# A change to a kernel

A Trainium2 kernel in Tile for eight cores. Each change is traced through the code before it is run; then its result is given, and at the end why.

## The inputs

From the reference program:

~~~python
kernel_name = 'mk_prb_d1_jaxref_r8_678f8f'
_drawn_inputs = setup_float32
def setup_float32(seed: int=0):
    np.random.seed(seed)
    _w = jnp.asarray
    def _L0_attn_setup():
        import jax, jax.numpy as jnp
        import numpy as np
        B, T, H = (4, 512, 256)
        G_EPS = 0.5
        LN_EPS = 1e-05
        INIT_STD = 0.02
        def _g_log(x):
            return jnp.where(x >= 0, jnp.log(jax.nn.relu(x) + G_EPS), -jax.nn.softplus(-x))
        key = jax.random.key(0)
        ks = jax.random.split(key, 4)
        return {'hidden_states': jax.random.normal(ks[0], (B, T, H), jnp.float32), 'W_z': jax.random.normal(ks[1], (H, H), jnp.float32) * INIT_STD, 'b_z': jnp.zeros((H,), jnp.float32), 'W_h': jax.random.normal(ks[2], (H, H), jnp.float32) * INIT_STD, 'b_h': jnp.zeros((H,), jnp.float32), 'ln_w': jnp.ones((H,), jnp.float32), 'ln_b': jnp.zeros((H,), jnp.float32), 'h0': jax.random.normal(ks[3], (H,), jnp.float32) * INIT_STD}
    _L0_attn_in = _L0_attn_setup()
    def _L0_ffn_setup():
        import jax, jax.numpy as jnp
        import numpy as np
        NUM_EXPERTS = 8
        TOP_K = 2
        HIDDEN = 256
        FFN = 704
        BATCH, SEQ = (2, 128)
        key = jax.random.key(0)
        ks = jax.random.split(key, 5)
        scale = 0.02
        hidden_states = jax.random.normal(ks[0], (BATCH, SEQ, HIDDEN), dtype=jnp.float32)
        w_gate = jax.random.normal(ks[1], (NUM_EXPERTS, HIDDEN), dtype=jnp.float32) * scale
        w1 = jax.random.normal(ks[2], (NUM_EXPERTS, FFN, HIDDEN), dtype=jnp.float32) * scale
        w2 = jax.random.normal(ks[3], (NUM_EXPERTS, HIDDEN, FFN), dtype=jnp.float32) * scale
        w3 = jax.random.normal(ks[4], (NUM_EXPERTS, FFN, HIDDEN), dtype=jnp.float32) * scale
        return {'hidden_states': hidden_states, 'w_gate': w_gate, 'w1': w1, 'w2': w2, 'w3': w3}
    _L0_ffn_in = _L0_ffn_setup()
    _d = {'L0_attn_hidden_states': _L0_attn_in['hidden_states'], 'L0_attn_W_z': _L0_attn_in['W_z'], 'L0_attn_b_z': _L0_attn_in['b_z'], 'L0_attn_W_h': _L0_attn_in['W_h'], 'L0_attn_b_h': _L0_attn_in['b_h'], 'L0_attn_ln_w': _L0_attn_in['ln_w'], 'L0_attn_ln_b': _L0_attn_in['ln_b'], 'L0_attn_h0': _L0_attn_in['h0'], 'L0_ffn_w_gate': _L0_ffn_in['w_gate'], 'L0_ffn_w1': _L0_ffn_in['w1'], 'L0_ffn_w2': _L0_ffn_in['w2'], 'L0_ffn_w3': _L0_ffn_in['w3']}
    _x0 = _d['L0_attn_hidden_states']
    _d['L0_attn_hidden_states'] = jax.random.normal(jax.random.fold_in(jax.random.key(0), 1), (2, 1024, 256), dtype=_x0.dtype)
    del _x0
    return _d
def setup_float32(seed=0):
    import zlib
    import numpy as np
    out = dict(_drawn_inputs(seed))
    spreads = {'L0_attn_b_z': (0.0, 1.18),
     'L0_attn_b_h': (0.0, 0.939),
     'L0_attn_ln_w': (1.0, 0.2),
     'L0_attn_ln_b': (0.0, 0.389)}
    factors = {'L0_attn_h0': 64.0,
     'L0_ffn_w_gate': 6.286,
     'L0_ffn_w1': 5.52,
     'L0_ffn_w2': 5.451,
     'L0_ffn_w3': 5.452,
     'L0_attn_W_h': 6.592}
    for name, (base, spread) in spreads.items():
        noise = np.random.default_rng([zlib.crc32(name.encode()), seed]).standard_normal(out[name].shape)
        drawn = base * np.exp(spread * noise) if base else spread * noise
        out[name] = jnp.asarray(drawn.astype(out[name].dtype))
    for name, factor in factors.items():
        out[name] = (out[name] * factor).astype(out[name].dtype)
    return out
def setup_inputs():
    return {k: jnp.asarray(v).astype(jnp.bfloat16) for k, v in setup_float32(0).items()}
~~~

## The kernel

This version passes the check below.

~~~python
import numpy as np
import concourse.bass as bass
from concourse import mybir
from contextlib import ExitStack
G = [list(range(8))]
C = 96
NTOT = 2 * 1025 * 256
BF = mybir.dt.bfloat16
F32 = mybir.dt.float32
U32 = mybir.dt.uint32
A = mybir.AluOpType
AF = mybir.ActivationFunctionType
AX = mybir.AxisListType
ET = mybir.EngineType
LNEXP = "natural_log_exp_and_others"
SILU = "silu_and_others"
def input_shard_spec():
    return {"L0_attn_hidden_states": (("core_a",), ("core_b", "hbm"), None)}
def kernel(tc, ins, outs):
    nc = tc.nc
    V, S, PE, GP, SY = nc.vector, nc.scalar, nc.tensor, nc.gpsimd, nc.sync
    x = ins["L0_attn_hidden_states"]
    out = outs[0]
    with ExitStack() as ctx:
        wk = ctx.enter_context(tc.sbuf_pool(name="wk", bufs=1))
        gp = ctx.enter_context(tc.sbuf_pool(name="gp", bufs=4))
        ps_l = ctx.enter_context(tc.psum_pool(name="ps_l", bufs=1))
        ps_b = ctx.enter_context(tc.psum_pool(name="ps_b", bufs=7))
        ctx.enter_context(tc.manual_schedule())
        def T(shape, dt, name):
            return wk.tile(shape, dt, name=name)
        def pb(shape, dt=F32):
            return ps_b.tile(shape, dt, name="pb")
        xt = T([128, 2, 256], BF, "xt")
        S.dma_start(out=xt[:], in_=x[0].rearrange("(n p) d -> p n d", p=128))
        S.preload_act_table_set(LNEXP)
        pid = SY.partition_id()
        w1, w2, w3 = ins["L0_ffn_w1"], ins["L0_ffn_w2"], ins["L0_ffn_w3"]
        mine = lambda w: w[bass.ds(pid, 1), :, :].rearrange("a r c -> (a r) c")
        wa = T([128, 2, 2, 704], BF, "wa")
        wb = T([128, 6, 256], BF, "wb")
        SY.dma_start_transpose(out=wa[:, :, 0, :], in_=mine(w3))
        SY.dma_start_transpose(out=wa[:, :, 1, :], in_=mine(w1))
        SY.dma_start_transpose(out=wb[:, 0:5, :], in_=mine(w2)[:, 0:640])
        w2r = T([128, 2, 64], BF, "w2r")
        SY.dma_start(out=w2r[:], in_=mine(w2)[:, 640:704].rearrange("(h p) f -> p h f", p=128))
        wg = T([128, 256], BF, "wg")
        brow = T([128, 2, 256], BF, "brow")
        epsc = T([128, 1], F32, "epsc")
        onesb = T([128, 256], BF, "onesb")
        V.memset(onesb[:], 1.0)
        V.memset(wg[:], 0.0)
        V.memset(brow[:], 0.0)
        V.memset(epsc[:], 1e-5)
        S.dma_start(out=wg[0:8, :], in_=ins["L0_ffn_w_gate"][:, :])
        wz = T([128, 2, 256], BF, "wz")
        wh = T([128, 2, 256], BF, "wh")
        S.dma_start(out=wz[:], in_=ins["L0_attn_W_z"][:, :].rearrange("(h p) d -> p h d", p=128))
        S.dma_start(out=brow[0:1, 0, :], in_=ins["L0_attn_b_z"][:].unsqueeze(0))
        S.dma_start(out=wh[:], in_=ins["L0_attn_W_h"][:, :].rearrange("(h p) d -> p h d", p=128))
        S.dma_start(out=brow[0:1, 1, :], in_=ins["L0_attn_b_h"][:].unsqueeze(0))
        h0 = T([128, 2], BF, "h0")
        SY.dma_start(out=h0[:], in_=ins["L0_attn_h0"][:].rearrange("(h p) -> p h", p=128))
        tab = np.full((8, 9), -1e30, np.float32)
        tab[:, 8] = 0.0
        for r in range(8):
            for q in range(8):
                if q // 4 == r // 4 and q < r:
                    tab[r, q] = 0.0
        table = nc.inline_tensor(tab, name="carry_mask")
        cmask = T([128, 9], F32, "cmask")
        SY.dma_start(out=cmask[:], in_=table[bass.ds(pid, 1), :].to_broadcast([128, 9]))
        lnw = T([128, 256], BF, "lnw")
        lnb = T([128, 256], BF, "lnb")
        SY.dma_start(out=lnw[:], in_=ins["L0_attn_ln_w"][:].unsqueeze(0).to_broadcast([128, 256]))
        SY.dma_start(out=lnb[:], in_=ins["L0_attn_ln_b"][:].unsqueeze(0).to_broadcast([128, 256]))
        onesf = T([128, 256], F32, "onesf")
        onesn = T([128, 128], F32, "onesn")
        ident = T([128, 128], BF, "ident")
        identf = T([128, 128], F32, "identf")
        triSf = T([128, 128], F32, "triSf")
        triS = T([128, 128], BF, "triS")
        iot = T([128, C, 8], BF, "iot")
        iota8 = T([128, 8], F32, "iota8")
        GP.affine_select(out=ident[:], in_=onesb[:, 0:128], pattern=[[-1, 128]], compare_op=A.is_equal, fill=0.0, base=0, channel_multiplier=1)
        GP.affine_select(out=triS[:], in_=onesb[:, 0:128], pattern=[[1, 128]], compare_op=A.is_gt, fill=0.0, base=0, channel_multiplier=-1)
        GP.iota(out=iota8[:], pattern=[[1, 8]], base=0, channel_multiplier=0, allow_small_or_imprecise_dtypes=True)
        GP.iota(out=iot[:], pattern=[[1, C], [0, 8]], base=1, channel_multiplier=0, allow_small_or_imprecise_dtypes=True)
        GP.memset(onesf[:], 1.0)
        GP.affine_select(out=triSf[:], in_=onesf[:, 0:128], pattern=[[1, 128]], compare_op=A.is_gt, fill=0.0, base=0, channel_multiplier=-1)
        GP.tensor_copy(identf[:], ident[:])
        GP.memset(onesn[:], 1.0 / NTOT)
        gt = T([128, 6, 2, 3, 128], BF, "gt")
        GP.memset(gt[0:64, 5], 0.0)
        GP.memset(wb[0:64, 5, :], 0.0)
        def warm(k):
            p = pb([128, 256])
            for _ in range(k):
                PE.matmul(p[:], lhsT=onesb[:, 0:128], rhs=onesb[:], start=True, stop=True)
        warm(10)
        st = T([128, 2, 6], F32, "st")
        mv = T([128, 2, 2], F32, "mv")
        for n in range(2):
            V.bn_stats(out=st[:, n, :], in_=xt[:, n, :])
        for n in range(2):
            V.bn_aggr(out=mv[:, n, :], in_=st[:, n, :])
        rstd = T([128, 2], F32, "rstd")
        pxT = pb([128, 2, 256], BF)
        for n in range(2):
            for dk in range(2):
                PE.transpose(pxT[:, dk, n * 128 : (n + 1) * 128], xt[:, n, dk * 128 : (dk + 1) * 128], ident[:])
        xT = T([128, 2, 256], BF, "xT")
        S.copy(xT[:], pxT[:])
        S.activation(rstd[:], mv[:, :, 1], AF.Ln, bias=epsc[:])
        S.activation(rstd[:], rstd[:], AF.Exp, scale=-0.5)
        pg_ = pb([128, 2, 128], BF)
        for dk in range(2):
            PE.transpose(pg_[:, dk, :], wg[:, dk * 128 : (dk + 1) * 128], ident[:])
        warm(2)
        wgT = T([128, 2, 8], BF, "wgT")
        V.tensor_copy(wgT[:], pg_[:, :, 0:8])
        lg = pb([128, 3, 8])
        for dk in range(2):
            PE.matmul(lg[:, 2, :], lhsT=onesb[:, 0:128], rhs=wgT[:, dk, :], start=dk == 0, stop=dk == 1)
        for n in range(2):
            for dk in range(2):
                PE.matmul(lg[:, n, :], lhsT=xT[:, dk, n * 128 : (n + 1) * 128], rhs=wgT[:, dk, :], start=dk == 0, stop=dk == 1)
        gs = T([128, 8], F32, "gs")
        xn = T([128, 2, 256], BF, "xn")
        V.tensor_copy(gs[:], lg[:, 2, :])
        for n in range(2):
            V.tensor_scalar(out=xn[:, n, :], in0=xt[:, n, :], scalar1=mv[:, n, 0:1], scalar2=rstd[:, n : n + 1], op0=A.subtract, op1=A.mult)
        def transpose4(src, name):
            p = pb([128, 2, 256], BF)
            for h in range(2):
                for dk in range(2):
                    PE.transpose(p[:, dk, h * 128 : (h + 1) * 128], src[:, h, dk * 128 : (dk + 1) * 128], ident[:])
            t = T([128, 2, 256], BF, name)
            S.copy(t[:], p[:])
            return t
        wzT = transpose4(wz, "wzT")
        warm(1)
        kz = pb([128, 2, 256])
        kh = pb([128, 2, 256])
        pxt = pb([128, 2, 256], BF)
        for n in range(2):
            for dk in range(2):
                PE.transpose(pxt[:, dk, n * 128 : (n + 1) * 128], xn[:, n, dk * 128 : (dk + 1) * 128], ident[:])
        xnT = T([128, 2, 256], BF, "xnT")
        S.copy(xnT[:], pxt[:])
        whT = transpose4(wh, "whT")
        lo_ = T([128, 2, 8], F32, "logits")
        t8 = T([128, 2, 8], F32, "t8")
        ix = T([128, 2, 8], U32, "ix")
        ixf = T([128, 2, 2], F32, "ixf")
        m0 = T([128, 2, 8], F32, "m0")
        m1 = T([128, 2, 8], F32, "m1")
        mask = T([128, 2, 8], BF, "mask")
        dl = T([128, 2, 8], F32, "dl")
        for n in range(2):
            V.scalar_tensor_tensor(out=lo_[:, n, :], in0=gs[:], scalar=mv[:, n, 0:1], in1=lg[:, n, :], op0=A.mult, op1=A.subtract, reverse1=True)
        for n in range(2):
            V.max(out=t8[:, n, :], in_=lo_[:, n, :])
        for n in range(2):
            V.max_index(out=ix[:, n, :], in_max=t8[:, n, :], in_values=lo_[:, n, :])
        V.tensor_copy(ixf[:], ix[:, :, 0:2])
        i8b = iota8[:].unsqueeze(1).to_broadcast([128, 2, 8])
        V.tensor_tensor(out=m0[:], in0=i8b, in1=ixf[:, :, 0:1].to_broadcast([128, 2, 8]), op=A.is_equal)
        V.tensor_tensor(out=m1[:], in0=i8b, in1=ixf[:, :, 1:2].to_broadcast([128, 2, 8]), op=A.is_equal)
        V.tensor_tensor(out=mask[:], in0=m0[:], in1=m1[:], op=A.add)
        for n in range(2):
            V.tensor_scalar(out=dl[:, n, :], in0=lo_[:, n, :], scalar1=t8[:, n, 0:1], scalar2=rstd[:, n : n + 1], op0=A.subtract, op1=A.mult)
        ex = T([128, 2, 8], F32, "ex")
        S.activation(ex[:], dl[:], AF.Exp)
        exm = T([128, 2, 8], F32, "exm")
        den = T([128, 2], F32, "den")
        rden = T([128, 2], F32, "rden")
        wt = T([128, 2, 8], BF, "wt")
        def proj(k, wT, i):
            for h in range(2):
                for dk in range(2):
                    PE.matmul(k[:, h, :], lhsT=wT[:, dk, h * 128 : (h + 1) * 128], rhs=xnT[:, dk, :], start=h == 0 and dk == 0, stop=False, skip_group_check=True)
                PE.matmul(k[:, h, :], lhsT=brow[:, i, h * 128 : (h + 1) * 128], rhs=onesb[:], start=False, stop=True, skip_group_check=True)
        proj(kz, wzT, 0)
        pos = pb([128, 2, 8])
        PE.matmul(pos[:, 0, :], lhsT=triS[:], rhs=mask[:, 0, :], start=True, stop=True)
        PE.matmul(pos[:, 1, :], lhsT=onesb[:, 0:128], rhs=mask[:, 0, :], start=True, stop=False)
        PE.matmul(pos[:, 1, :], lhsT=triS[:], rhs=mask[:, 1, :], start=False, stop=True)
        pm = T([128, 2, 8], BF, "pm")
        V.scalar_tensor_tensor(out=pm[:], in0=pos[:], scalar=1.0, in1=mask[:], op0=A.add, op1=A.mult)
        proj(kh, whT, 1)
        kzf = kz[:].rearrange("p h t -> p (h t)")
        khf = kh[:].rearrange("p h t -> p (h t)")
        P = T([128, 2, C, 8], BF, "P")
        for n in range(2):
            V.tensor_tensor(out=P[:, n, :, :], in0=iot[:], in1=pm[:, n, :].unsqueeze(1).to_broadcast([128, C, 8]), op=A.is_equal)
        wr = T([128, 2, 128], BF, "wr")
        xnf = T([128, 2, 256], F32, "xnf")
        for n in range(2):
            GP.tensor_scalar(out=xnf[:, n, :], in0=xt[:, n, :], scalar1=mv[:, n, 0:1], scalar2=rstd[:, n : n + 1], op0=A.subtract, op1=A.mult)
        for wi in range(2):
            GP.tensor_copy(wr[:, :, wi * 64 : wi * 64 + 64], wa[:, :, wi, 640:704])
        l = T([128, 512], F32, "l")
        xm = T([128, 512], F32, "xm")
        rl = T([128, 512], F32, "rl")
        l2 = T([128, 512], F32, "l2")
        gv = T([128, 512], F32, "gv")
        sp = T([128, 2, 256], F32, "sp")
        S.activation(l[:], kzf, AF.Abs)
        S.activation(l[:], l[:], AF.Exp, scale=-1.0)
        S.activation(l[:], l[:], AF.Ln, bias=1.0)
        V.tensor_tensor(out=exm[:], in0=ex[:], in1=mask[:], op=A.mult)
        V.tensor_scalar(out=xm[:], in0=khf, scalar1=0.0, scalar2=None, op0=A.min)
        S.activation(rl[:], khf, AF.Relu)
        S.activation(l2[:], xm[:], AF.Exp)
        S.activation(rl[:], rl[:], AF.Ln, bias=1.0, scale=2.0)
        S.activation(l2[:], l2[:], AF.Ln, bias=1.0)
        GP.tensor_tensor(out=gv[:], in0=rl[:], in1=xm[:], op=A.add)
        V.tensor_reduce(out=den[:], in_=exm[:], axis=AX.X, op=A.add)
        V.scalar_tensor_tensor(out=sp[:].rearrange("p h t -> p (h t)"), in0=kzf, scalar=0.0, in1=l[:], op0=A.max, op1=A.add)
        V.reciprocal(rden[:], den[:])
        V.tensor_tensor(out=wt[:], in0=exm[:], in1=rden[:].unsqueeze(2).to_broadcast([128, 2, 8]), op=A.mult)
        xg = T([128, 8, 2, C], BF, "xg")
        rx = T([128, 8, 2, C], BF, "rx")
        pgs = {}
        for n in range(2):
            for c in range(2):
                for dk in range(2):
                    if n == 0:
                        pgs[c, dk] = pb([128, C // 2, 8])
                    PE.matmul(pgs[c, dk][:], lhsT=xn[:, n, dk * 128 : (dk + 1) * 128], rhs=P[:, n, c * (C // 2) : (c + 1) * (C // 2), :], start=n == 0, stop=n == 1)
        Bx = pb([128, 2, 256])
        proj(Bx, wzT, 0)
        PE.matmul(Bx[:, 0, :], lhsT=triSf[:], rhs=sp[:, 0, :], start=False, stop=True, skip_group_check=True)
        PE.matmul(Bx[:, 1, :], lhsT=onesf[:, 0:128], rhs=sp[:, 0, :], start=False, stop=False, skip_group_check=True)
        PE.matmul(Bx[:, 1, :], lhsT=triSf[:], rhs=sp[:, 1, :], start=False, stop=True, skip_group_check=True)
        warm(16)
        for c in range(2):
            for dk in range(2):
                V.tensor_copy(xg[:, :, dk, c * (C // 2) : (c + 1) * (C // 2)].rearrange("p e s -> p s e"), pgs[c, dk][:])
        with tc.collective(replica_groups=G, shared_outs=[rx[:]], sems=1) as cc:
            i = cc.remote_dma_broadcast_einops(rx[:], xg[:], remote_sem=cc.sems[0], rearrange="R p S k f -> S p R k f")
            cc.wait_inc(cc.sems[0], i, acquire=[rx[:]])
        GP.tensor_tensor(out=gv[:, 256:512], in0=gv[:, 256:512], in1=l2[:, 256:512], op=A.subtract)
        g0 = T([128, 4, 2], F32, "g0")
        V.tensor_scalar(out=g0[:, 0, :], in0=h0[:], scalar1=0.0, scalar2=None, op0=A.min)
        V.tensor_scalar(out=g0[:, 1, :], in0=h0[:], scalar1=0.0, scalar2=None, op0=A.max)
        S.activation(g0[:, 2, :], g0[:, 0, :], AF.Exp)
        S.activation(g0[:, 2, :], g0[:, 2, :], AF.Ln, bias=1.0)
        S.activation(g0[:, 1, :], g0[:, 1, :], AF.Ln, bias=1.0, scale=2.0)
        PT = T([C, 2, 8, 128], BF, "PT")
        Pw = T([128, 2, 8, C], BF, "Pw")
        def weigh(n):
            GP.tensor_tensor(out=Pw[:, n, :, :].rearrange("p e s -> p s e"), in0=P[:, n, :, :], in1=wt[:, n, :].unsqueeze(1).to_broadcast([128, C, 8]), op=A.mult)
        def ptrans(n, eng):
            p = pb([C, 8, 128], BF)
            for e in range(8):
                PE.transpose(p[:, e, :], Pw[:, n, e, :], ident[:])
            eng(PT[:, n, :, :], p[:])
        pw2 = pb([64, 256], BF)
        for h in range(2):
            PE.transpose(pw2[:, h * 128 : (h + 1) * 128], w2r[:, h, :], ident[:])
        S.copy(wb[64:128, 5, :], pw2[:])
        M = T([128, 2, 257], F32, "M")
        V.memset(M[:, :, 0:1], -1e30)
        dd = T([128, 2, 2, 256], F32, "dd")
        Ss = T([128, 2, 256], F32, "Ss")
        ag = T([128, 9, 2, 2], F32, "ag")
        le = T([128, 2, 2], F32, "le")
        V.memset(ag[:, 8, :, 1], 1.0)
        u = T([128, 2, 256], F32, "u")
        V.tensor_tensor(out=u[:, 0, :], in0=Bx[:, 0, :], in1=gv[:, 0:256], op=A.add)
        V.tensor_tensor(out=u[:, 0, :], in0=u[:, 0, :], in1=l2[:, 0:256], op=A.subtract)
        for h in range(2):
            if h == 1:
                V.tensor_tensor(out=u[:, 1, :], in0=Bx[:, 1, :], in1=gv[:, 256:512], op=A.add)
            V.tensor_tensor_scan(out=M[:, h, 1:257], data0=u[:, h, :], data1=u[:, h, :], initial=-1e30, op0=A.max, op1=A.max)
            GP.tensor_tensor(out=dd[:, h, 0, :], in0=M[:, h, 0:256], in1=M[:, h, 1:257], op=A.subtract)
        for h in range(2):
            V.tensor_tensor(out=dd[:, h, 1, :], in0=u[:, h, :], in1=M[:, h, 1:257], op=A.subtract)
        R = T([128, 2, 256], F32, "R")
        ys = T([C, 8, 256], BF, "ys")
        def g1p(g, j):
            ps = []
            for p, wi in ((0, 1), (1, 0)):
                if j == 5 and p == 1:
                    break
                pp = pb([128, 3, 128])
                for dk in range(2):
                    w = wa[:, dk, wi, j * 128 : (j + 1) * 128] if j < 5 else wr[:, dk, :]
                    PE.matmul(pp[:, :, 0:C], lhsT=w, rhs=rx[:, 4 * g : 4 * g + 3, dk, :], start=dk == 0, stop=dk == 1, skip_group_check=True)
                    PE.matmul(pp[:, :, C:128], lhsT=w, rhs=rx[:, 4 * g + 3, dk, :].rearrange("p (t s) -> p t s", t=3), start=False, stop=dk == 1, skip_group_check=True)
                ps.append(pp)
            o = 64 if j == 5 else 0
            p1 = ps[0][o:128]
            p3 = ps[1][:] if j < 5 else ps[0][0:64]
            return p1, p3, o, g, j
        def g1v(p1, p3, o, g, j):
            s1 = gp.tile([128, 3, 128], BF, name="s1")
            S.activation(s1[o:128], p1, AF.Silu)
            V.tensor_tensor(out=gt[o:128, j, g, :, :], in0=s1[o:128], in1=p3, op=A.mult)
        def g2p(g, t):
            py = pb([128, 256])
            for c in range(6):
                PE.matmul(py[:], lhsT=gt[:, c, g, t, :], rhs=wb[:, c, :], start=c == 0, stop=c == 5)
            return py
        def g2v(py, g, t, eng):
            eng(ys[:, 4 * g + t, :], py[0:C])
            eng(ys[32 * t : 32 * t + 32, 4 * g + 3, :], py[C:128])
        for h in range(2):
            S.activation(dd[:, h, :, :], dd[:, h, :, :], AF.Exp)
        S.preload_act_table_set(SILU)
        for h in range(2):
            V.tensor_tensor_scan(out=Ss[:, h, :], data0=dd[:, h, 0, :], data1=dd[:, h, 1, :], initial=0.0, op0=A.mult, op1=A.add)
            if h == 0:
                V.tensor_copy(le[:, :, 0], M[:, :, 256])
        V.tensor_copy(le[:, :, 1], Ss[:, :, 255])
        V.tensor_tensor(out=R[:], in0=kz[:], in1=sp[:], op=A.subtract)
        V.tensor_tensor(out=R[:], in0=R[:], in1=Bx[:], op=A.subtract)
        GP.tensor_tensor(out=g0[:, 0, :], in0=g0[:, 0, :], in1=g0[:, 2, :], op=A.subtract)
        GP.tensor_tensor(out=g0[:, 0, :], in0=g0[:, 0, :], in1=g0[:, 1, :], op=A.add)
        GP.tensor_copy(ag[:, 8, :, 0], g0[:, 0, :])
        with tc.collective(replica_groups=G, shared_outs=[ag[:, 0:8]], sems=1) as cc:
            i = cc.remote_dma_broadcast_einops(ag[:, 0:8], le[:], remote_sem=cc.sems[0], repeat="R p h f -> S p R h f")
            cc.wait_inc(cc.sems[0], i, acquire=[ag[:, 0:8]])
        for j in range(3):
            g1v(*g1p(0, j))
        cM = T([128, 2, 9], F32, "cM")
        mc = T([128, 2], F32, "mc")
        Sc = T([128, 2], F32, "Sc")
        Mn = T([128, 2, 256], F32, "Mn")
        ea = T([128, 2, 256], F32, "ea")
        eb = T([128, 2, 256], F32, "eb")
        V.tensor_tensor(out=cM[:], in0=ag[:, :, :, 0].rearrange("p r h -> p h r"), in1=cmask[:].unsqueeze(1).to_broadcast([128, 2, 9]), op=A.add)
        V.tensor_reduce(out=mc[:], in_=cM[:], axis=AX.X, op=A.max)
        for h in range(2):
            V.tensor_scalar(out=Mn[:, h, :], in0=M[:, h, 1:257], scalar1=mc[:, h : h + 1], scalar2=None, op0=A.max)
            GP.tensor_tensor(out=ea[:, h, :], in0=M[:, h, 1:257], in1=Mn[:, h, :], op=A.subtract)
        V.tensor_tensor(out=cM[:], in0=cM[:], in1=mc[:].unsqueeze(2).to_broadcast([128, 2, 9]), op=A.subtract)
        for j in range(3, 6):
            g1v(*g1p(0, j))
        S.preload_act_table_set(LNEXP)
        sl = T([128, 2], F32, "sl")
        sg = T([128, 9, 2], F32, "sg")
        sq0 = T([128, 2], F32, "sq0")
        sln = T([128, 2], F32, "sln")
        S.activation(cM[:], cM[:], AF.Exp)
        V.tensor_tensor(out=cM[:], in0=cM[:], in1=ag[:, :, :, 1].rearrange("p r h -> p h r"), op=A.mult)
        V.tensor_reduce(out=Sc[:], in_=cM[:], axis=AX.X, op=A.add)
        for h in range(2):
            GP.tensor_tensor(out=R[:, h, :], in0=Mn[:, h, :], in1=R[:, h, :], op=A.add)
            S.activation(ea[:, h, :], ea[:, h, :], AF.Exp)
            S.activation(eb[:, h, :], Mn[:, h, :], AF.Exp, scale=-1.0, bias=mc[:, h : h + 1])
            V.tensor_tensor(out=Ss[:, h, :], in0=Ss[:, h, :], in1=ea[:, h, :], op=A.mult)
            V.scalar_tensor_tensor(out=Ss[:, h, :], in0=eb[:, h, :], scalar=Sc[:, h : h + 1], in1=Ss[:, h, :], op0=A.mult, op1=A.add)
        for h in range(2):
            S.activation(Ss[:, h, :], Ss[:, h, :], AF.Ln)
            V.scalar_tensor_tensor(out=Ss[:, h, :], in0=Ss[:, h, :], scalar=1.0, in1=R[:, h, :], op0=A.mult, op1=A.add, accum_out=sln[:, h : h + 1])
        lhT = ps_l.tile([128, 2, 256], F32, name="lhT")
        lhf = lhT[:].rearrange("p n f -> p (n f)")
        q = [g2p(0, 0), g2p(0, 1), g2p(0, 2)]
        weigh(0)
        for t in range(3):
            g2v(q[t], 0, t, V.tensor_copy)
        V.tensor_reduce(out=sg[:, 8, 0:1], in_=g0[:, 0, :], axis=AX.X, op=A.add)
        V.tensor_tensor(out=sq0[:], in0=g0[:, 0, :], in1=g0[:, 0, :], op=A.mult)
        V.tensor_reduce(out=sg[:, 8, 1:2], in_=sq0[:], axis=AX.X, op=A.add)
        V.tensor_scalar(out=sg[:, 8, :], in0=sg[:, 8, :], scalar1=2.0, scalar2=None, op0=A.mult)
        b0 = g1p(1, 0)
        for h in range(2):
            for n in range(2):
                PE.matmul(lhT[:, n, h * 128 : (h + 1) * 128], lhsT=Ss[:, h, n * 128 : (n + 1) * 128], rhs=identf[:], start=h == 0 and n == 0, stop=True, skip_group_check=True)
        b1 = g1p(1, 1)
        junk = T([128, 512], F32, "junk")
        S.activation(junk[:], lhf, AF.Square, accum_out=sl[:, 1:2])
        V.tensor_reduce(out=sl[:, 0:1], in_=sln[:], axis=AX.X, op=A.add)
        with tc.collective(replica_groups=G, shared_outs=[sg[:, 0:8, :]], sems=1) as cc:
            i = cc.remote_dma_broadcast_einops(sg[:, 0:8, :], sl[:], remote_sem=cc.sems[0], repeat="R p f -> S p R f")
            cc.wait_inc(cc.sems[0], i, acquire=[sg[:, 0:8, :]])
        S.preload_act_table_set(SILU)
        weigh(1)
        pre = T([128, 2, 256], F32, "pre")
        for n in range(2):
            GP.tensor_tensor(out=pre[:, n, :], in0=xt[:, n, :], in1=lnb[:], op=A.add)
        g1v(*b0)
        g1v(*b1)
        for j in range(2, 6):
            g1v(*g1p(1, j))
        S.preload_act_table_set(LNEXP)
        ss = T([128, 2], F32, "ss")
        V.tensor_reduce(out=ss[:], in_=sg[:].rearrange("p r f -> p f r"), axis=AX.X, op=A.add)
        ptrans(0, V.tensor_copy)
        pst = pb([128, 2])
        PE.matmul(pst[:], lhsT=onesn[:], rhs=ss[:], start=True, stop=True)
        q = [g2p(1, 0), g2p(1, 1), g2p(1, 2)]
        ry = T([C, 8, 256], BF, "ry")
        mm = T([128, 2], F32, "mm")
        V.tensor_copy(mm[:], pst[:])
        vv = T([128, 2], F32, "vv")
        V.scalar_tensor_tensor(out=vv[:, 0:1], in0=mm[:, 0:1], scalar=mm[:, 0:1], in1=mm[:, 1:2], op0=A.mult, op1=A.subtract)
        S.activation(vv[:, 0:1], vv[:, 0:1], AF.Ln, scale=-float(NTOT) / (NTOT - 1))
        S.activation(vv[:, 0:1], vv[:, 0:1], AF.Exp, scale=-0.5)
        g2v(q[0], 1, 0, V.tensor_copy)
        V.scalar_tensor_tensor(out=vv[:, 1:2], in0=mm[:, 0:1], scalar=-1.0, in1=vv[:, 0:1], op0=A.mult, op1=A.mult)
        hs = T([128, 2, 256], F32, "hs")
        st2 = T([128, 2, 6], F32, "st2")
        mv2 = T([128, 2, 2], F32, "mv2")
        rs2 = T([128, 2], F32, "rs2")
        for n in range(2):
            S.activation(hs[:, n, :], lhT[:, n, :], AF.Exp, bias=vv[:, 1:2], scale=vv[:, 0:1])
        g2v(q[1], 1, 1, V.tensor_copy)
        g2v(q[2], 1, 2, S.copy)
        ptrans(1, S.copy)
        warm(14)
        for n in range(2):
            V.tensor_tensor(out=hs[:, n, :], in0=hs[:, n, :], in1=xnf[:, n, :], op=A.add)
            V.bn_stats(out=st2[:, n, :], in_=hs[:, n, :])
            V.bn_aggr(out=mv2[:, n, :], in_=st2[:, n, :])
        with tc.collective(replica_groups=G, shared_outs=[ry[:]], sems=1) as cc:
            i = cc.remote_dma_broadcast_einops(ry[:], ys[:], remote_sem=cc.sems[0], rearrange="R p S f -> S p R f")
            cc.wait_inc(cc.sems[0], i, acquire=[ry[:]])
        for n in range(2):
            S.activation(rs2[:, n : n + 1], mv2[:, n, 1:2], AF.Ln, bias=epsc[:])
            S.activation(rs2[:, n : n + 1], rs2[:, n : n + 1], AF.Exp, scale=-0.5)
        for n in range(2):
            V.scalar_tensor_tensor(out=hs[:, n, :], in0=hs[:, n, :], scalar=mv2[:, n, 0:1], in1=lnw[:], op0=A.subtract, op1=A.mult)
        for n in range(2):
            V.scalar_tensor_tensor(out=pre[:, n, :], in0=hs[:, n, :], scalar=rs2[:, n : n + 1], in1=pre[:, n, :], op0=A.mult, op1=A.add)
        ob = T([128, 2, 256], BF, "ob")
        ov = out[:, :, :].rearrange("b t d -> (b t) d").rearrange("(r n p) d -> p r n d", n=2, p=128)
        fin = [T([128, 8, 256], BF, f"fin{n}") for n in range(2)]
        with tc.collective(replica_groups=G, shared_outs=[f[:] for f in fin], sems=4) as cc:
            incs = []
            for n in range(2):
                pf = pb([128, 256])
                for e in range(8):
                    PE.matmul(pf[:], lhsT=PT[:, n, e, :], rhs=ry[:, e, :], start=e == 0, stop=e == 7)
                V.tensor_tensor(out=ob[:, n, :], in0=pre[:, n, :], in1=pf[:], op=A.add)
                for q in range(2):
                    w = slice(q * 64, q * 64 + 64)
                    incs.append(cc.remote_dma_broadcast_einops(fin[n][w], ob[w, n, :], remote_sem=cc.sems[2 * n + q], repeat="R p f -> S p R f"))
            for k in range(4):
                cc.wait_inc(cc.sems[k], incs[k], acquire=[fin[k // 2][(k % 2) * 64 : (k % 2) * 64 + 64]])
        for k in range(4):
            n, w = k // 2, slice((k % 2) * 64, (k % 2) * 64 + 64)
            (S if k % 2 else SY).dma_start(out=ov[w, :, n, :], in_=fin[n][w])
~~~

## The check

Each version is built for the chip and then run in the instruction-level simulator with its race detector on. The run must end, and the outputs must be finite and agree with the reference within bounds. A version can fail by a data race, a semaphore race, a deadlock, NaN or inf, wrong values, a read of memory that it has not written, or a refusal by the build. The simulator fills memory that was never written with NaN and refuses most reads of bytes that still belong to an earlier tile. Tile gives a tile its slot at its first write; tiles of one tag take their slots in the order in which the code first writes them, while other ready work may be reordered; a deadlock over slots is found when the kernel is built.

## Change 1, to the kernel above

~~~diff
--- before.py
+++ after.py
@@ -12,6 +12,7 @@
 AF = mybir.ActivationFunctionType
 AX = mybir.AxisListType
 ET = mybir.EngineType
+ENGS = mybir.ALL_ENGINES
 LNEXP = "natural_log_exp_and_others"
 SILU = "silu_and_others"
 def input_shard_spec():
@@ -234,6 +235,9 @@
         PE.matmul(Bx[:, 0, :], lhsT=triSf[:], rhs=sp[:, 0, :], start=False, stop=True, skip_group_check=True)
         PE.matmul(Bx[:, 1, :], lhsT=onesf[:, 0:128], rhs=sp[:, 0, :], start=False, stop=False, skip_group_check=True)
         PE.matmul(Bx[:, 1, :], lhsT=triSf[:], rhs=sp[:, 1, :], start=False, stop=True, skip_group_check=True)
+        cnt = pb([128, 8])
+        for n in range(2):
+            PE.matmul(cnt[:], lhsT=onesb[:, 0:128], rhs=mask[:, n, :], start=n == 0, stop=n == 1)
         warm(16)
         for c in range(2):
             for dk in range(2):
@@ -278,6 +282,12 @@
             GP.tensor_tensor(out=dd[:, h, 0, :], in0=M[:, h, 0:256], in1=M[:, h, 1:257], op=A.subtract)
         for h in range(2):
             V.tensor_tensor(out=dd[:, h, 1, :], in0=u[:, h, :], in1=M[:, h, 1:257], op=A.subtract)
+        cmax = T([128, 1], F32, "cmax")
+        flag = T([128, 1], mybir.dt.int32, "flag")
+        wov = T([128, 8, 2], F32, "wov")
+        V.tensor_reduce(out=cmax[:], in_=cnt[:], axis=AX.X, op=A.max)
+        V.scalar_tensor_tensor(out=wov[:].rearrange("p e n -> p n e"), in0=pm[:], scalar=C + 0.5, in1=wt[:], op0=A.is_gt, op1=A.mult)
+        V.tensor_scalar(out=flag[:], in0=cmax[:], scalar1=C + 0.5, scalar2=None, op0=A.is_gt)
         R = T([128, 2, 256], F32, "R")
         ys = T([C, 8, 256], BF, "ys")
         def g1p(g, j):
@@ -323,6 +333,9 @@
         with tc.collective(replica_groups=G, shared_outs=[ag[:, 0:8]], sems=1) as cc:
             i = cc.remote_dma_broadcast_einops(ag[:, 0:8], le[:], remote_sem=cc.sems[0], repeat="R p h f -> S p R h f")
             cc.wait_inc(cc.sems[0], i, acquire=[ag[:, 0:8]])
+        pre = T([128, 2, 256], F32, "pre")
+        for n in range(2):
+            GP.tensor_tensor(out=pre[:, n, :], in0=xt[:, n, :], in1=lnb[:], op=A.add)
         for j in range(3):
             g1v(*g1p(0, j))
         cM = T([128, 2, 9], F32, "cM")
@@ -356,9 +369,53 @@
         for h in range(2):
             S.activation(Ss[:, h, :], Ss[:, h, :], AF.Ln)
             V.scalar_tensor_tensor(out=Ss[:, h, :], in0=Ss[:, h, :], scalar=1.0, in1=R[:, h, :], op0=A.mult, op1=A.add, accum_out=sln[:, h : h + 1])
+        q = [g2p(0, 0), g2p(0, 1), g2p(0, 2)]
+        fn = {k: T([128, 6, 256], BF, f"fn{k}") for k in (1, 3)}
+        fn2 = T([128, 2, 704], BF, "fn2")
+        fT = T([128, 6, 6, 128], BF, "fT")
+        fs = T([128, 2, 256], BF, "fs")
+        fg = T([128, 6, 256], BF, "fg")
+        fy = T([128, 256], F32, "fy")
+        wsh = T([128, 7, 2], F32, "wsh")
+        p = pb([128, 6, 128], BF)
+        pu = pb([128, 2, 256])
+        ovf = nc.values_load(flag[0:1, 0:1], engines=ENGS, min_val=0, max_val=1)
+        with tc.If(ovf > 0):
+            S.preload_act_table_set(SILU)
+            with tc.For_i(0, 8, 1) as e:
+                for k, w in ((1, w1), (3, w3)):
+                    SY.dma_start(out=fn[k][:, 0:5, :], in_=w[bass.ds(e, 1), 0:640, :].rearrange("a (j p) d -> p (a j) d", p=128))
+                    SY.dma_start(out=fn[k][0:64, 5, :], in_=w[bass.ds(e, 1), 640:704, :].rearrange("a p d -> p (a d)"))
+                SY.dma_start(out=fn2[:], in_=w2[bass.ds(e, 1), :, :].rearrange("a (h p) f -> p (a h) f", p=128))
+                for j in range(6):
+                    z = 128 if j < 5 else 64
+                    f = slice(j * 128, j * 128 + z)
+                    for h in range(2):
+                        PE.transpose(p[:, h, 0:z], fn[1][0:z, j, h * 128 : (h + 1) * 128], ident[0:z, 0:z])
+                        PE.transpose(p[:, 2 + h, 0:z], fn[3][0:z, j, h * 128 : (h + 1) * 128], ident[0:z, 0:z])
+                        PE.transpose(p[0:z, 4 + h, :], fn2[:, h, f], ident[:])
+                    if j < 5:
+                        S.copy(fT[:, j], p[:])
+                    else:
+                        S.copy(fT[:, j, 0:4, 0:z], p[:, 0:4, 0:z])
+                        S.copy(fT[0:z, j, 4:6, :], p[0:z, 4:6, :])
+                    for k in range(2):
+                        for dk in range(2):
+                            PE.matmul(pu[0:z, k, :], lhsT=fT[:, j, 2 * k + dk, 0:z], rhs=xnT[:, dk, :], start=k == 0 and dk == 0, stop=dk == 1, skip_group_check=True)
+                    S.activation(fs[0:z, 0, :], pu[0:z, 0, :], AF.Silu)
+                    S.copy(fs[0:z, 1, :], pu[0:z, 1, :])
+                    GP.tensor_tensor(out=fg[0:z, j, :], in0=fs[0:z, 0, :], in1=fs[0:z, 1, :], op=A.mult)
+                for n in range(2):
+                    for j in range(6):
+                        z = 128 if j < 5 else 64
+                        PE.matmul(pu[:, n, :], lhsT=fg[0:z, j, n * 128 : (n + 1) * 128], rhs=fT[0:z, j, 4:6, :], start=j == 0, stop=j == 5)
+                    S.activation(fy[:], pu[:, n, :], AF.Copy, scale=wov[:, 0, n : n + 1])
+                    GP.tensor_tensor(out=pre[:, n, :], in0=fy[:], in1=pre[:, n, :], op=A.add)
+                GP.tensor_copy(wsh[:], wov[:, 1:8, :])
+                GP.tensor_copy(wov[:, 0:7, :], wsh[:])
+            S.preload_act_table_set(LNEXP)
         lhT = ps_l.tile([128, 2, 256], F32, name="lhT")
         lhf = lhT[:].rearrange("p n f -> p (n f)")
-        q = [g2p(0, 0), g2p(0, 1), g2p(0, 2)]
         weigh(0)
         for t in range(3):
             g2v(q[t], 0, t, V.tensor_copy)
@@ -366,10 +423,10 @@
         V.tensor_tensor(out=sq0[:], in0=g0[:, 0, :], in1=g0[:, 0, :], op=A.mult)
         V.tensor_reduce(out=sg[:, 8, 1:2], in_=sq0[:], axis=AX.X, op=A.add)
         V.tensor_scalar(out=sg[:, 8, :], in0=sg[:, 8, :], scalar1=2.0, scalar2=None, op0=A.mult)
-        b0 = g1p(1, 0)
         for h in range(2):
             for n in range(2):
                 PE.matmul(lhT[:, n, h * 128 : (h + 1) * 128], lhsT=Ss[:, h, n * 128 : (n + 1) * 128], rhs=identf[:], start=h == 0 and n == 0, stop=True, skip_group_check=True)
+        b0 = g1p(1, 0)
         b1 = g1p(1, 1)
         junk = T([128, 512], F32, "junk")
         S.activation(junk[:], lhf, AF.Square, accum_out=sl[:, 1:2])
@@ -379,9 +436,6 @@
             cc.wait_inc(cc.sems[0], i, acquire=[sg[:, 0:8, :]])
         S.preload_act_table_set(SILU)
         weigh(1)
-        pre = T([128, 2, 256], F32, "pre")
-        for n in range(2):
-            GP.tensor_tensor(out=pre[:, n, :], in0=xt[:, n, :], in1=lnb[:], op=A.add)
         g1v(*b0)
         g1v(*b1)
         for j in range(2, 6):
~~~

### Trace

**Step 1. The diff, hunk by hunk.**
- New name `ENGS`.
- New PSUM tile `cnt`, tag `pb`, two matmuls over `mask`, before `warm(16)`.
- New SBUF tiles `cmax`, `flag` (int32) and `wov` [128,8,2], written by three Vector operations.
- `pre` and its two GP additions move up, after the `ag` collective.
- The `q` matmuls move up. New tiles `fn1`, `fn3`, `fn2`, `fT`, `fs`, `fg`, `fy`, `wsh`; two `pb` tiles `p` and `pu`; a register load, an `If`, and a `For_i` of 8 trips.
- `b0 = g1p(1, 0)` moves behind the `lhT` matmuls.
- The old `pre` block is removed.

**Step 2. Slots of `pb` around `cnt`.** There are seven slots. When `cnt` is first written, `kz` is live (read later by `R`), the four `pgs` are live, `Bx` is live, and `cnt` makes seven. `kh` was last read by `xm` and `rl`, both printed earlier. `warm(16)` needs an eighth slot. Is that a cycle? Its slot can come from `pgs[0, 0]`, released by `V.tensor_copy(xg[...], pgs[c, dk][:])`. That copy waits only for the `pgs` matmuls, which precede `warm` on PE, and for earlier Vector work (`wt`, `rden`, `exm`), whose inputs come from ScalarE and earlier matmuls. Nothing on that path waits for `warm`. PE stalls briefly and proceeds. The release is printed after the allocation, but Vector is a separate queue. The cost is time.

**Step 3. After `warm`.** `pw2` takes a slot freed by another `xg` copy. `cnt` is released by `V.tensor_reduce(out=cmax[:], in_=cnt[:], ...)`, which is issued before the first `g1p`. Before it Vector waits for `Bx`, `gv` and `l2`, none behind a new `pb` tile. `kz` and `Bx` are released by the two `R` operations. The `g1p(0, j)` calls hold two tiles at a time. No circular wait is found.

**Step 4. Values of `cnt`, `flag` and `wov`.** `cnt` sums `mask` over 128 partitions and two trips, n=0 with start and n=1 with stop, so every partition holds the count per expert, at most 256, exact in fp32. It has its own bank. `pm` holds position plus one, at most 256, which bf16 holds exactly. `C + 0.5` is 96.5, so a pair is in `wov` exactly when no slot 1..96 in `iot` matches it. Shapes agree: `pm` and `wt` are [128,2,8], and the view of `wov` is `p n e`, [128,2,8]. `flag` becomes 0 or 1 in int32, within `min_val=0, max_val=1`. Vector reads one PSUM tensor in the reduce and SBUF elsewhere.

**Step 5. The moved `pre`.** It reads `xt` and `lnb`, both loaded by DMAs near the start. It is written whole for n=0 and n=1 before the loop adds to it and before the final Vector operation reads it. No read under that name precedes the new write. The removed block held no explicit wait.

**Step 6. The moved `q`.** `g2p(0, t)` reads `gt[:, c, 0, t, :]` for c = 0..5, all written by `g1v(*g1p(0, j))` for j up to 5 (the lower half of chunk 5 by a memset). `wb` is complete too. Three tiles stay live across the branch; with `p` and `pu` that is five of seven. After the branch, `g2v` frees the three, then `b0` and `b1` take four. It fits.

**Step 7. Path of the skipped branch.** Each core loads its own `flag`; no collective stands inside the `If`, so cores may disagree without losing a signal. Skipped, the branch leaves `pre` as `xt + lnb`, and nothing after reads `fn`, `fT`, `fg`, `fy` or `wsh`. The table set on entry is `LNEXP`; the taken branch loads `SILU` and ends with `LNEXP`, so `S.activation` afterwards finds its functions on both paths.

**Step 8. Body of the loop, if taken.** Trip j=0: z=128; six transposes fill `p` [128,6,128] bf16, 1536 bytes of one bank. `S.copy(fT[:, j], p[:])` copies all of it. j=3 is the same. j=5: z=64; only `[:, 0:4, 0:64]` and `[0:64, 4:6, :]` are written and copied, and the later reads are exactly `fT[:, 5, 2k+dk, 0:64]` and `fT[0:64, 5, 4:6, :]`. `fn[k][0:64, 5]` is loaded by its own DMA. No unwritten byte is read.

**Step 9. Accumulation in `pu`.** The start at k=0, dk=0 clears the bank's bits in the quadrants written; k=1 then overwrites at dk=0 and adds at dk=1, which the Trainium skill's PSUM page states for disjoint columns. In the down projection, n=1 starts and clears bits, but n=0 is finished, and bits, not data, are cleared. The ScalarE read of `pu[:, 0, :]` and PE's write to the same bank are ordered by Tile's bank tracking.

**Step 10. Arithmetic of the loop.** k=0 is `w1` through Silu and k=1 is `w3`, as in `g1v`. `fg` is [ffn, token] and gives token rows against w2 transposed. The scale is `wov[:, 0, n]`; the shift through `wsh` moves expert e+1 to index 0, trip 0 to trip 7, with index 7 left stale but not needed again. GP touches only SBUF. The back edge is a full barrier, so reusing single buffers is ordered.

**Step 11. Build questions.** The DRAM views merge `a` of size 1 into `(a j)` or `(a d)`, where strides would not chain for a larger `a`; a size-one dimension has no step to respect. Whether `mybir.ALL_ENGINES` exists and how `values_load` is built stand outside the printed lines. The new tiles add about 24 KiB per partition to roughly 110 KiB, below 208 KiB.

**Step 12. `b0` behind `lhT`.** `lhT` has its own pool of one; its matmuls need `Ss`, finished by Vector. The `g1p(1, 0)` matmuls depend on `rx` only. The swap breaks no dependency.

**Step 13. Weighing.** No fault follows from the lines. The riskiest new access is `cnt`, which makes `warm(16)` the eighth claimant of seven slots; the `xg` copies close it because they do not depend on `warm`. What remains open is the builder's handling of the branch, the nested loop and the merged views. The forecast is a pass.

Verdict before the run: it passes the check (chance of passing: 70 in 100).

### Result

The version passed the check.

## Why change 1 passed

A near version deadlocked:

~~~text
concourse.bass_interp.DeadlockException: Deadlock detected!
Tile pb_587 (needed by I-568, BassTileConditionalBlock from kernel.py::381) is waiting for a slot of tag 'pb' (without tag= or offset=, a tile's tag is its name) of pool 'ps_b' (bufs=7); only 3 of that tag's slots are held (by pb_525, pb_532, pb_539), but this control-flow block can't start until as many are free as its body uses.
If the tiles on a line above must be live at the same time, raise bufs= for their tag or give some of them another tag.
Core 0, ins I-706, InstTensorTensor from kernel.py::258 deadlocked waiting for instruction I-568, BassTileConditionalBlock from kernel.py::381 to start in instruction I-706
[cut]
~~~

From that version to this one:

~~~diff
--- before.py
+++ after.py
@@ -378,4 +378,6 @@
         fy = T([128, 256], F32, "fy")
         wsh = T([128, 7, 2], F32, "wsh")
+        p = pb([128, 6, 128], BF)
+        pu = pb([128, 2, 256])
         ovf = nc.values_load(flag[0:1, 0:1], engines=ENGS, min_val=0, max_val=1)
         with tc.If(ovf > 0):
@@ -389,5 +391,4 @@
                     z = 128 if j < 5 else 64
                     f = slice(j * 128, j * 128 + z)
-                    p = pb([128, 6, 128], BF)
                     for h in range(2):
                         PE.transpose(p[:, h, 0:z], fn[1][0:z, j, h * 128 : (h + 1) * 128], ident[0:z, 0:z])
@@ -399,5 +400,4 @@
                         S.copy(fT[:, j, 0:4, 0:z], p[:, 0:4, 0:z])
                         S.copy(fT[0:z, j, 4:6, :], p[0:z, 4:6, :])
-                    pu = pb([128, 2, 256])
                     for k in range(2):
                         for dk in range(2):
@@ -407,9 +407,8 @@
                     GP.tensor_tensor(out=fg[0:z, j, :], in0=fs[0:z, 0, :], in1=fs[0:z, 1, :], op=A.mult)
                 for n in range(2):
-                    p = pb([128, 256])
                     for j in range(6):
                         z = 128 if j < 5 else 64
-                        PE.matmul(p[:], lhsT=fg[0:z, j, n * 128 : (n + 1) * 128], rhs=fT[0:z, j, 4:6, :], start=j == 0, stop=j == 5)
-                    S.activation(fy[:], p[:], AF.Copy, scale=wov[:, 0, n : n + 1])
+                        PE.matmul(pu[:, n, :], lhsT=fg[0:z, j, n * 128 : (n + 1) * 128], rhs=fT[0:z, j, 4:6, :], start=j == 0, stop=j == 5)
+                    S.activation(fy[:], pu[:, n, :], AF.Copy, scale=wov[:, 0, n : n + 1])
                     GP.tensor_tensor(out=pre[:, n, :], in0=fy[:], in1=pre[:, n, :], op=A.add)
                 GP.tensor_copy(wsh[:], wov[:, 1:8, :])
~~~

The easiest place to break was the slot demand of the conditional block. `q = [g2p(0, 0), g2p(0, 1), g2p(0, 2)]` holds three of the seven `pb` slots across it. Their readers, `g2v(q[t], 0, t, V.tensor_copy)`, come only after the block.

The near version called `pb(...)` inside the body: `p` and `pu` in each of six `j` trips and `p` in each of two `n` trips, 14 tiles as traced. Its message states the deciding rule: the block "can't start until as many are free as its body uses". Three slots were held (pb_525, pb_532, pb_539, likely the `q` tiles), so four were free and still too few. The exact demand is not printed. The block I-568 therefore needed slots whose release was ordered behind it. I-706, likely an operation of `weigh`, waited for the block.

Here `p = pb([128, 6, 128], BF)` and `pu = pb([128, 2, 256])` stand before the `If`, and the body creates no `pb` tile. The down projection reuses `pu[:, n, :]`. Three held plus two makes five of seven. Sharing is sound: by the PSUM page `start` clears bits over the bank, not data, and the n=0 sum is complete before n=1 starts.

Whether the check took the overflow branch is not printed.

On a chip. No chip run of this version is shown, and a pass in the simulator leaves that open.

The trace in hindsight. The forecast was right. Step 6 decided it with five of seven slots, but it did not know the message's rule, that this block can't start until as many slots of tag `pb` are free as its body uses. Step 13 therefore named `cnt` as the riskiest access instead of the block.

Step 3 is false in "calls hold two tiles at a time": at j=5 the loop breaks at p=1, so that call holds one. Step 12 is false in "depend on `rx` only": these matmuls also read `wa` as `lhsT`.

The 110 KiB of step 11 recounts well; the new tiles come nearer to 23 than to 24 KiB, which changes nothing. The result settles its doubts about `mybir.ALL_ENGINES`, `values_load` and the merged views at the build; these had rested on unprinted builder behaviour. It does not show the values of the taken branch.

To carry over. When a conditional block is put between the write and the read of PSUM tiles, count the slots held across it and the other tiles of the same tag that its body uses. As the message puts it, the block can't start until as many slots are free as its body uses.
